# A change to a kernel

A Trainium2 kernel in raw Bass. Each change is traced through the code before it is run; then its result is given, and at the end why.

## The inputs

From the reference program:

~~~python
kernel_name = 'mk_recurrent_d1_jaxref_r4_ec16e7'
~~~

The reference program's inputs, by name, type and shape:

~~~text
L0_attn_x: float32 [8, 512, 512]
L0_attn_Wq: float32 [512, 512]
L0_attn_Wk: float32 [512, 128]
L0_attn_Wv: float32 [512, 128]
L0_attn_Wo: float32 [512, 512]
L0_attn_head_scales: float32 [8]
L0_ffn_gate_w: float32 [8, 512]
L0_ffn_W: float32 [512, 512]
L0_ffn_atoms: float32 [64, 4096]
L0_ffn_expert_atom_weights: float32 [8, 64]
L0_ffn_importance: float32 [8, 4096]
L0_ffn_mask_idx: int32 [4096]
~~~

## The kernel

This version passes the check below. Parts that the changes do not touch are left out, as marked.

~~~python
from contextlib import ExitStack
import concourse.bass as bass
from concourse import mybir
F32 = mybir.dt.float32
F32R = mybir.dt.float32r
BF16 = mybir.dt.bfloat16
I32 = mybir.dt.int32
U32 = mybir.dt.uint32
ALU = mybir.AluOpType
ACT = mybir.ActivationFunctionType
AX = mybir.AxisListType.X
P = 128
B, T, C = 8, 512, 512
NI = T // P
NC = C // P
NT = B * NI
H, KVH, DH = 8, 2, 64
# ... lines 18 to 20 left out
E, A, NS = 8, 64, 4096
NSC = NS // P
TOPK = 2
NJ = (TOPK * B * T + E * (P - 1)) // P
CAP = B * T
# ... lines 26 to 32 left out
GROWS = 72
NG = B * H
J4 = 4
NB = C // J4
OFF = {3: 0, 2: 512, 1: 896, 0: 1152}
TRI = 1280
BANK = {"s3": 0, "s2": 1, "g3": 2, "s01": 0, "g2": 1, "g01": 2}
# ... lines 40 to 43 left out
def tile_at(g, r):
    for i in range(NI):
        n = batch_at(g, r + 2 * i)
        if n is not None:
            return n * NI + i
    return None
R_NORM, R_XT, R_PB, R_ROPE, R_LEAD = -6, -5, -4, -3, -2
R_GEO, R_K0, R_K1, R_MAX, R_CHOICES, R_ROUTE, R_PAIRS = 4, 5, 6, 6, 8, 9, 10
def _step_uses(g):
    uses = []
    if 0 <= g < NG - 2:
        uses += [("qt", g + 2)]
    for v, r in ((0, R_K0), (1, R_K1)):
        n = batch_at(g, r)
        if n is not None:
            uses += [("kh", n, v), ("kl", n, v)]
    n = batch_at(g, R_GEO)
    if n is not None:
        uses += [("tk", n), ("tq", n)]
    if route_at(g) is not None:
        uses += [("route", route_at(g))]
    t = tile_at(g, R_XT)
    if t is not None:
        uses += [("xt", t), ("pa", t)]
    t = tile_at(g, R_PB)
    if t is not None:
        uses += [("pb", t)]
    n = batch_at(g, R_MAX)
    if n is not None:
# ... lines 73 to 76 left out
USES = [("xt", 0), ("xt", 1), ("pa", 0), ("pb", 0), ("xt", 2), ("pa", 1), ("pb", 1), ("xt", 3), ("pa", 2), ("pb", 2),
        ("pa", 3), ("pb", 3)] + [("w", k) for k in range(NC)] \
    + [("tk", 0), ("tq", 0), ("kh", 0, 0), ("kl", 0, 0), ("mm", 0), ("kh", 0, 1), ("kl", 0, 1), ("qt", 0), ("qt", 1)]
for g_ in range(FIRST, NG):
# ... lines 81 to 84 left out
def build(nc, x, Wq, Wk, Wv, Wo, head_scales, gate_w, ffn_W, atoms, expert_atom_weights, importance,
          mask_idx, c_ident, c_rope, c_dirs, c_onehot, c_rows, out):
    xn_d = nc.dram_tensor("xn_d", (B * T, C), F32, kind="Internal").ap()
    ao_d = nc.dram_tensor("ao_d", (B * T, C), F32, kind="Internal").ap()
    key_d = nc.dram_tensor("key_d", (NS,), I32, kind="Internal").ap()
    y_d = nc.dram_tensor("y_d", (NJ * P, C), F32, kind="Internal").ap()
    pair_d = nc.dram_tensor("pair_d", ((E * CT + E) * P, 2), F32, kind="Internal").ap()
    upd_d = nc.dram_tensor("upd_d", (C * NB + P, E * J4), F32, kind="Internal").ap()
    x_f = x.rearrange("b t c -> (b t) c")
    out_f = out.rearrange("b t c -> (b t) c")
    with ExitStack() as ctx:
# ... lines 96 to 104 left out
        before = keep("before", [P, P], BF16)
        rows_f = keep("rows_f", [P, NJ + 2 * E + 3])
        spreads = ExitStack()
        WT = spreads.enter_context(nc.sbuf_tensor("WT", [P, NC, C], F32))
        spreads.close()
        WOH = keep("WOH", [P, NC, C], F32R)
# ... lines 111 to 123 left out
        tokn = keep("tokn", [P, NT])
        LPOS = keep("LPOS", [P, NT, TOPK])
        IX = keep("IX", [P, NT, E], U32)
# ... lines 127 to 129 left out
        DP = whole.enter_context(nc.sbuf_tensor("DP", [P, NC * E * C], F32))
        whole.close()
        DPL = keep("DPL", [P, NC * E * C], F32R)
# ... lines 133 to 138 left out
        EQB = DP[:, 2 * NS:2 * NS + NS // 2].bitcast(BF16)
        SIG = DP[:, 3 * NS:3 * NS + NSC * E]
        WQ = DP[:, NS + NS // 2:2 * NS].rearrange("p (k n) -> p k n", k=NC)
        WKV = DP[:, 4 * NS - NC * 2 * KC:4 * NS].rearrange("p (k n) -> p k n", k=NC)
        QK_AT = 3 * NS + 512
        WEX = DP[:, 4 * NS - P * E:4 * NS].rearrange("p (b e j) -> p b e j", e=E, j=J4)
        SG = [psum(f"sg{k}", [P, 512]) for k in range(3)]
        CB = [psum(f"cb{k}", [P, 512]) for k in range(2)]
        OB = psum("O", [P, 512])
        O = OB[:, 0:NI * DH].rearrange("p (i d) -> p i d", i=NI)
        work = [psum(f"work{k}", [P, 512]) for k in range(2)]
        attn = ExitStack()
        def sb(name, shape, dt=F32):
            return attn.enter_context(nc.sbuf_tensor(name, shape, dt))
        proj = ExitStack()
        top = [0]
        def pb(name, shape, dt=F32):
            n = 1
            for m in shape[1:]:
                n *= m
            top[0] += -(-n * (2 if dt == BF16 else 4) // 32) * 32
            return proj.enter_context(nc.sbuf_tensor(name, shape, dt))
        WXH = pb("WXH", [P, NC, WCOLS], F32R)
        WXL = pb("WXL", [P, NC, WCOLS], F32R)
        rope = pb("rope", [P, 2, NI, DH])
        eaw = pb("eaw", [E, A])
        est = pb("est", [E, 4])
        awT = pb("awT", [A, E])
        idx_col = pb("idx_col", [P, NSC], I32)
        ibits = pb("ibits", [P, 2, NSC], I32)
        fcol = pb("fcol", [P, 4, NSC])
        idx_t = pb("idx_t", [NSC, 3, P], I32)
        UPD = pb("UPD", [P, NSC, E])
# ... lines 172 to 178 stand in the diff
        XTL = [pb(f"XTL{k}", [P, NC, P], F32R) for k in range(2)]
        bst = pb("bst", [P, 6])
        mv = [pb(f"mv{k}", [P, 2]) for k in range(2)]
        veps = [pb(f"veps{k}", [P, 1]) for k in range(2)]
        rstd = [pb(f"rstd{k}", [P, 1]) for k in range(2)]
        rt1 = pb("rt1", [P, H + KVH, DH])
        rt2 = pb("rt2", [P, H + KVH, DH])
        proj.close()
        proj_end = top[0]
        top[0] = 0
        def rb(name, shape, dt=F32):
            n = 1
            for m in shape[1:]:
                n *= m
            top[0] += -(-n * (2 if dt == BF16 else 4) // 32) * 32
            return keep(name, shape, dt)
        OH = rb("OH", [P, NT, TOPK, E])
        cnti = rb("cnti", [P, 2, E], I32)
        padc = rb("padc", [P, 5, E])
        ones_f = rb("ones_f", [P, E])
        ecol = rb("ecol", [P, 4, E])
        ec1 = rb("ec1", [P, 4])
        TIX = rb("TIX", [P, 1], I32)
        posf = rb("posf", [P, NT, TOPK])
        posi = rb("posi", [P, NT, TOPK], I32)
        cmpj = rb("cmpj", [P, NJ, E])
        ejf = rb("ejf", [P, NJ])
        eji = rb("eji", [P, NJ], I32)
        last_heads = ExitStack()
        AOL = last_heads.enter_context(nc.sbuf_tensor("AOL", [P, NI, C], F32))
        last_heads.close()
        WOL = rb("WOL", [P, NC, C], F32R)
        XG = [rb(f"XG{k}", [P, C])[:] for k in range(4)]
        YG = [rb(f"YG{k}", [P, C])[:] for k in range(2)]
# ... lines 213 to 215 left out
        GL = rb("GL", [P, NJ])
        assert top[0] <= proj_end
        FX = [keep(f"FX{k}", [P, C]) for k in range((proj_end - top[0]) // (4 * C))]
        keep("rest_of_proj", [P, (proj_end - top[0]) % (4 * C) // 4])
        maskN = sb("maskN", [P, P], BF16)
        dirs = sb("dirs", [P, 2, H, 3])
        onehot = sb("onehot", [P, H])
        hs = sb("hs", [P, 3, H])
        mhalf = sb("mhalf", [P, 1])
        at = [0]
        def carve(*shape):
            n = 1
            for m in shape:
                n *= m
            at[0] += n
            names = "abcd"[:len(shape)]
            return DP[:, at[0] - n:at[0]].rearrange(f"p ({' '.join(names)}) -> p {' '.join(names)}",
                                                    **dict(zip(names, shape)))
        QHL = [carve(NI, H, 2, DH) for k in range(2)]
        AO = carve(NI, C)
        KHD = carve(NI, KVH, 2, DH)
        KLD = carve(NI, KVH, 2, DH)
        assert at[0] <= 3 * NS
        QK = DP[:, QK_AT:QK_AT + NI * (H + KVH) * DH].rearrange("p (i n) -> p i n", i=NI)
        QR = [sb(f"QR{k}", [P, QC + KC]) for k in range(2)]
        V = sb("V", [P, 3, NI, KVH, DH])
        gt = [sb(f"gt{k}", [P, NI, H, 3]) for k in range(2)]
        TQ = sb("TQ", [P, NI, 24])
        TK = sb("TK", [P, NI, 80])
        QN = sb("QN", [P, NI, 16])
        GX = sb("GX", [P, NI, 16])
        NMG = sb("NMG", [P, 2, NI, H])
# ... lines 248 to 254 stand in the diff
        NM = sb("NM", [P, 2, NI])
        LS = sb("LS", [P, 2, 2, NI])
        RL = sb("RL", [P, 3, 2, NI])
        RR = sb("RR", [P, 2, NI])
        PT = [sb(f"PT{k}", [P, TRI]) for k in range(2)]
        GT = sb("GT", [P, 2, TRI])
        CTS = sb("CTS", [P, 2, TRI])
        attn.close()
        XS = [PT[k // 2][:, k % 2 * C:(k % 2 + 1) * C] for k in range(4)]
        def x_tile(t):
            return XS[t - 2] if 2 <= t < 6 else X[t % 2][:]
        def x_arrived(eng, t):
            if 2 <= t < 6:
                eng.wait_ge(xs_in[t - 2], 16)
            else:
                eng.wait_ge(x_in[t % 2], 16 if t < 2 else 16 * (t // 2 - 1))
        WF = GT[:].rearrange("p a n -> p (a n)")[:, 0:NC * C].rearrange("p (k c) -> p k c", k=NC)
        zsrc = CTS[:].rearrange("p a n -> p (a n)")[:, 0:(E * CT + E) * 2]
        UPX = CTS[:].rearrange("p a n -> p (a n)")[:, 1024:1024 + NSC * 3 * E * J4 // 2].bitcast(BF16) \
            .rearrange("p (n a w) -> p n a w", n=NSC, a=3)
        TB = [work[0], work[1], CB[0], CB[1]]
        YB = [SG[0], SG[1], SG[2], OB]
        PL = cmpj[0:NJ].rearrange("j n e -> j (n e)")[:, 0:2 * P].rearrange("j (p e) -> j p e", e=2)
        experts = ExitStack()
        DPH = experts.enter_context(nc.sbuf_tensor("DPH", [P, NC * E * C], F32R))
        DPHv = DPH[:].rearrange("p (c e b j) -> p c b e j", c=NC, e=E, j=J4)
        experts.close()
        WOR = AOL
        FY = [[keep(f"FY{k}{m}", [P, C]) for m in range(TOPK)] for k in range(FS)]
        FO = [keep(f"FO{k}", [P, C]) for k in range(FS)]
        FA = [keep(f"FA{k}", [P, C])[:] for k in range(AHEAD)]
        keep("rest_of_experts", [P, NC * E * C - 3 * FS * C - AHEAD * C])
        FX += [keep(f"FX{k}", [P, C]) for k in range(len(FX), XS_AHEAD)]
# ... lines 288 to 291 left out
        passed = sem("passed")
        weights_in = sem("weights_in")
# ... lines 294 to 324 left out
        gs_full = sem("gs_full")
# ... lines 326 to 329 left out
        c_made = sem("c_made")
# ... lines 331 to 354 left out
        xg_read = sem("xg_read")
        xgh_made = sem("xgh_made")
        xgt_made = sem("xgt_made")
        dph_made = sem("dph_made")
        dpl_made = sem("dpl_made")
        wo_in = sem("wo_in")
        wo_made = sem("wo_made")
        yg_made = sem("yg_made")
        y_full = sem("y_full")
        y_out = [sem(f"y_out{k}") for k in range(2)]
        fy_in = [sem(f"fy_in{k}") for k in range(FS)]
        fx_in = [sem(f"fx_in{k}") for k in range(XS_AHEAD)]
        fa_in = [sem(f"fa_in{k}") for k in range(4 + AHEAD)]
        s_full = sem("s_full")
        z_made = sem("z_made")
        g_made = sem("g_made")
        sg_made = sem("sg_made")
        fo_made = sem("fo_made")
        out_out = [sem(f"out_out{k}") for k in range(FS)]
        block = ctx.enter_context(nc.Block())
        def head_slot(t):
            return t if t < 4 else 4 + (t - 4) % AHEAD
        def head_rows(t):
            return XG[(NJ + t) % 4] if t < 4 else FA[(t - 4) % AHEAD]
        def work_wait(eng, sems, name):
            eng.wait_ge(sems[WHERE[name] % 2], WHERE[name] // 2 + 1)
        def work_emptied(eng, name):
            eng.wait_ge(work_free[WHERE[name] % 2], WHERE[name] // 2 + 2)
        def wsem(name, sems):
            return sems[WHERE[name] % 2]
        def wbank(name):
            return work[WHERE[name] % 2]
        EXPS = {"s3": 1, "s2": 2, "g3": 3, "s01": 5, "g2": 6, "g01": 8}
# ... lines 388 to 394 stand in the diff
        @block.sync
        def _(sp):
            def load_x(t):
                where = xs_in[t - 2] if 2 <= t < 6 else x_in[t % 2]
                sp.dma_start(x_tile(t), x_f[t * P:(t + 1) * P, :]).then_inc(where, 16)
# ... lines 400 to 406 stand in the diff
            for dst, src in ((WKV[:, :, 0:KC], Wk), (WKV[:, :, KC:2 * KC], Wv)):
                sp.dma_start(dst, src.rearrange("(k p) n -> p k n", p=P)).then_inc(weights_in, 16)
            load_x(2)
            sp.dma_start(rope[:], c_rope.rearrange("p (a i d) -> p a i d", a=2, i=NI)).then_inc(rope_in, 16)
            load_x(3)
            sp.wait_ge(pre["dve"], DVE_KEYS)
            sp.dma_start(key_d.rearrange("(n p) -> n p", p=P), idx_t[:, 2, :]).then_inc(keys_out, 16)
            for dst, src in ((imp_sb, importance), (at_sb, atoms),
                             (rows_f[:], c_rows), (hs[:, 1, :], head_scales.rearrange("(a h) -> a h", a=1).broadcast_to((P, H))),
                             (dirs[:], c_dirs.rearrange("p (a h d) -> p a h d", a=2, h=H)), (onehot[:], c_onehot)):
                sp.dma_start(dst, src).then_inc(consts_in, 16)
            sp.wait_ge(keys_out, 16)
            sp.dma_start(idx_row, key_d.rearrange("(a s) -> a s", a=1).broadcast_to((P, NS))).then_inc(keys_in, 16)
            sp.dma_start(WF[:], ffn_W.rearrange("(k p) c -> p k c", p=P)).then_inc(late_in, 16)
            load_x(4)
            load_x(5)
            def traffic(t):
                row = t * P
                sp.wait_ge(xn_made, t + 1)
                sp.dma_start(xn_d[row:row + P, :], XN[t % 2][:]).then_inc(xn_out[t % 2], 16)
                if 6 <= t + 2 < NT:
                    load_x(t + 2)
            def heads_out(b, half):
                src = AOL[:] if b == B - 1 else AO
                cols = slice(half * (C // 2), (half + 1) * (C // 2))
                sp.wait_ge(ao_made, b * H + (half + 1) * REP)
                sp.dma_start(ao_d[b * T:b * T + T, cols].rearrange("(i p) c -> p i c", p=P), src[:, :, cols]) \
                    .then_inc(ao_out[half], 16)
            for i in range(NI):
                traffic(i)
                if i == 0:
                    sp.wait_ge(zero_made, 1)
                    sp.dma_start(pair_d.rearrange("(p n) e -> p (n e)", p=P), zsrc).then_inc(zeroed, 16)
            for g in range(FIRST, NG - H):
                if g > 0 and g % H == 0:
                    heads_out(g // H - 1, 1)
                t = tile_at(g, R_NORM)
                if t is not None:
# ... lines 445 to 454 left out
            def load_sums(c):
                sp.dma_start(DP[:, c * E * C:(c + 1) * E * C], upd_d[c * P * NB:(c + 1) * P * NB, :]
# ... lines 457 to 459 left out
            for made in (khi_made, qhi_made, klo_made, qlo_made):
                sp.wait_ge(made, NT)
# ... lines 462 to 466 left out
            work_wait(sp, work_full, ("qt", NG - H - 1))
            load_sums(0)
            work_wait(sp, work_full, ("qt", NG - 1))
# ... lines 470 to 490 left out
            for t in range(4, 9):
                load_heads(t)
            for t in range(NT):
                if t + 9 < NT:
                    load_heads(t + 9)
                sp.wait_ge(fo_made, t + 1)
                sp.dma_start(out_f[t * P:(t + 1) * P, :], FO[t % FS][:]).then_inc(out_out[t % FS], 16)
                if t + XS_AHEAD < NT:
                    load_residual(t + XS_AHEAD)
            for k in range(FS):
                sp.wait_ge(out_out[k], 16 * (NT // FS + 1))
        @block.gpsimd
        def _(pool):
            def low(n, i):
                q = QHL[n % 2]
                pool.wait_ge(khi_made, n * NI + (i + 1))
                pool.tensor_tensor(KLD[:, i, :, :, :],
                                   QK[:, i, QC:].rearrange("p (v d) -> p v d", v=KVH).unsqueeze(2)
                                   .broadcast_to((P, KVH, 2, DH)),
                                   KHD[:, i, :, :, :], op=ALU.subtract).then_inc(klo_made, 1)
                pool.wait_ge(qhi_made, n * NI + (i + 1))
                pool.tensor_tensor(q[:, i, :, 1, :], QK[:, i, 0:QC].rearrange("p (h d) -> p h d", h=H),
                                   q[:, i, :, 0, :], op=ALU.subtract).then_inc(qlo_made, 1)
            def inverse_deviation(t):
                pool.wait_ge(stats_made, t + 1)
                pool.tensor_tensor(rstd[t % 2][:], veps[t % 2][:], mhalf[:], op=ALU.pow).then_inc(rstd_made, 1)
            def scatter(c):
                pool.wait_ge(scattered, 16 * c) if c > 0 else pool.wait_ge(spread_out, 16 * SPREADS)
                pool.sem_inc(passed, 1)
                pool.indirect_dma_start(
                    out=upd_d, out_offset=bass.IndirectOffsetOnAxis(ap=DSTI[:, c:c + 1], axis=0),
                    in_=UPDX[:, c, :], in_offset=None, compute_op=ALU.add).then_inc(scattered, 16)
            def one_head_rows(g):
# ... lines 524 to 532 stand in the diff
            pool.memset(before[:], 1.0).then_inc(pre["pool"], 1)
            pool.wait_ge(pre["pool"], 2)
            pool.affine_select(out=maskN[:], in_=maskN[:], compare_op=ALU.is_ge, fill=NEG, base=0,
                               pattern=[[-1, P]], channel_multiplier=1).then_inc(fills, 1)
            pool.affine_select(out=before[:], in_=before[:], compare_op=ALU.is_gt, fill=0.0, base=0,
# ... lines 538 to 544 stand in the diff
            pool.sem_inc(z_made, FS)
            pool.sem_inc(xg_read, 4)
            for t in range(NI):
                inverse_deviation(t)
            for i in range(NI):
                low(0, i)
            one_head_rows(0)
            one_head_rows(1)
            inverse_deviation(NI)
            pool.wait_ge(zeroed, 16)
            pool.wait_ge(pre["dve"], DVE_PLACES)
            def scatter_pairs(b):
                pool.wait_ge(prow_made, b + 1)
                if b > 0:
                    pool.wait_ge(pairs_out, b * (16 * NI * TOPK))
                pool.sem_inc(passed, 1)
                for i in range(NI):
                    for m in range(TOPK):
                        pool.indirect_dma_start(
# ... lines 564 to 577 stand in the diff
                    scatter_pairs(g // H)
            pool.wait_ge(tix_made, 1)
            pool.wait_ge(lists_made, 1)
            pool.wait_ge(pairs_out, 16 * TOPK * NT)
            pool.indirect_dma_start(
                out=PL.rearrange("j p e -> j (p e)"), out_offset=None, in_=pair_d.rearrange("(j p) e -> j (p e)", p=P),
                in_offset=bass.IndirectOffsetOnAxis(ap=TIX[0:NJ, 0:1], axis=0)).then_inc(pairs_in, 16)
            pool.wait_ge(lists_made, LISTS)
            for j in range(NJ):
                pool.wait_ge(xg_read, j + 1)
                pool.sem_inc(passed, 1)
                pool.indirect_dma_start(
                    out=XG[j % 4], out_offset=None, in_=xn_d,
                    in_offset=bass.IndirectOffsetOnAxis(ap=TLI[:, j:j + 1], axis=0)).then_inc(xg_in[j % 4], 16)
            pool.wait_ge(posi_made, 1)
            for k in range(2):
                pool.wait_ge(y_out[k], 16 * ((NJ + 1 - k) // 2 + 1))
            for t in range(NT):
                pool.wait_ge(z_made, t + 1)
                pool.sem_inc(passed, 1)
                for m in range(TOPK):
                    pool.indirect_dma_start(
                        out=FY[t % FS][m][:], out_offset=None, in_=y_d,
                        in_offset=bass.IndirectOffsetOnAxis(ap=posi[:, t, m:m + 1], axis=0)).then_inc(fy_in[t % FS], 16)
        @block.tensor
        def _(pe):
            def tr(dst, src, rows=P):
                return pe.transpose(dst, src, ident[0:rows, 0:rows])
            def transpose_x(t):
                name, i = ("xt", t), t % 2
                pe.wait_ge(xn_made, t + 1)
                work_wait(pe, work_free, name)
                for c in range(NC):
# ... lines 611 to 625 left out
            def project_rest(t):
                project(("pb", t), slice(QC, WCOLS))
# ... lines 628 to 654 left out
                to_rows(("qt", g), lambda i: QHL[n % 2][:, i, h, :, :].rearrange("p a d -> p (a d)"), P)
            def emptied_scores(g, group):
                if group in ("s3", "s2", "g3"):
                    done = (g - 1) * 8 + EXPS[{"s3": "s01", "s2": "g2", "g3": "g01"}[group]]
                else:
                    done = g * 8 + EXPS[{"s01": "s3", "g2": "s2", "g01": "g3"}[group]]
                if done > 0:
                    pe.wait_ge(l_made, done)
            def scores(g, group):
                n, h = g // H, g % H
                v = h // REP
                if group == "s3":
                    work_emptied(pe, ("qt", g))
                    if h % REP == 0:
                        work_emptied(pe, ("kh", n, v))
                        work_emptied(pe, ("kl", n, v))
                emptied_scores(g, group)
                bank = SG[BANK[group]]
                for i, at_ in {"s3": ((3, 0),), "s2": ((2, 0),), "s01": ((1, 0), (0, 2 * P))}[group]:
                    end = at_ + P * (i + 1)
                    q = QT[g % 2][:, i * P:(i + 1) * P]
                    pe.matmul(bank[:, at_:end], q, K1[:, v, 0:end - at_], start=True, stop=False)
                    pe.matmul(bank[:, at_:end], q, K2[:, v, 0:end - at_], start=False, stop=False)
                    last = pe.matmul(bank[:, end - P:end], identb[:], maskN[:], start=False, stop=True)
                last.then_inc(sc_full, 1)
            def rank_one(g, group):
                n, h = g // H, g % H
                if group == "g3":
                    pe.wait_ge(kg_made, g + 1)
                    if h == 0:
                        work_emptied(pe, ("tq", n))
                emptied_scores(g, group)
# ... lines 687 to 693 stand in the diff
            def weight_rows(g, k):
                pe.wait_ge(c_made, g * NI + (1, 2, 4)[k])
                u = g * 3 + k
                if u >= 2:
                    pe.wait_ge(ct_made, u - 1)
                at_ = (OFF[3], OFF[2], OFF[1])[k]
                for j in range((4, 3, 3)[k]):
                    last = tr(CB[u % 2][:, j * P:(j + 1) * P], PT[g % 2][:, at_ + j * P:at_ + (j + 1) * P])
                last.then_inc(ct_full, 1)
            def values(g, i):
                n, h = g // H, g % H
                if i == NI - 1 and g > 0:
                    pe.wait_ge(ao_made, g)
                pe.wait_ge(ct_made, g * 3 + {3: 1, 2: 2, 1: 3, 0: 3}[i])
                for j in range(i + 1):
                    o = OFF[i] + j * P
                    last = pe.matmul(O[:, i, :], CTS[:, g % 2, o:o + P], V[:, n % 3, j, h // REP, :],
                                     start=j == 0, stop=j == i)
                if i == 0:
                    last.then_inc(o_full, 1)
            def route_counts(b):
                name = ("route", b)
                pe.wait_ge(route_cs, b + 1)
                work_wait(pe, work_free, name)
                dst = wbank(name)
                for i in range(NI):
                    for j in range(i):
                        pe.matmul(dst[:, i * E:(i + 1) * E], ones_row[:], CSB[:, j, :], start=j == 0, stop=False)
                    pe.matmul(dst[:, i * E:(i + 1) * E], before[:], CSB[:, i, :], start=i == 0, stop=True)
                for j in range(NI):
                    last = pe.matmul(dst[:, NI * E:(NI + 1) * E], ones_row[:], CSB[:, j, :],
                                     start=j == 0, stop=j == NI - 1)
                last.then_inc(wsem(name, work_full), 1)
# ... lines 727 to 732 left out
            def step(g):
                ahead, now, behind = 0 <= g < NG - 1, g >= 0, g > 0
# ... lines 735 to 745 left out
                if 0 <= g < NG - 2:
# ... lines 747 to 754 left out
                for v, r in ((0, R_K0), (1, R_K1)):
                    n = batch_at(g, r)
                    if n is not None:
                        k_rows(n, v)
                n = batch_at(g, R_GEO)
                if n is not None:
                    geo_rows(n)
                if route_at(g) is not None:
                    route_counts(route_at(g))
                t = tile_at(g, R_XT)
                if t is not None:
# ... lines 766 to 770 left out
                if -1 <= g < NG - 2:
                    scores(g + 2, "s3")
                if t is not None:
                    project_q(t)
                t = tile_at(g, R_PB)
                if t is not None:
                    project_rest(t)
                n = batch_at(g, R_MAX)
                if n is not None:
                    geo_maxima(n)
                if g == NG - 2:
# ... lines 782 to 787 left out
            pe.wait_ge(weights_in, 16 * 4)
            pe.wait_ge(pre["dve"], DVE_SOFTMAX + 1)
            for k in range(NC):
                last = tr(SG[2][:, 64 + k * E:64 + (k + 1) * E], gw[:, k * P:(k + 1) * P], E)
# ... lines 792 to 822 left out
            pe.wait_ge(fills, FILLS)
# ... lines 824 to 845 left out
            for g in range(FIRST, NG):
                step(g)
            for i in (3, 2, 1, 0):
                values(NG - 1, i)
            pe.wait_ge(lists_made, LISTS)
            pe.wait_ge(ct_made, NG * 3)
# ... lines 852 to 891 left out
            pe.wait_ge(l_made, NG * 8)
            pe.wait_ge(ao_made, NG)
# ... lines 894 to 897 left out
            for t in range(NT):
                out_project(t)
                if t + 4 < NT:
                    rows_in(NJ + t + 4)
        @block.scalar
        def _(act):
# ... lines 904 to 914 left out
            def take_rest(t):
                name, n, i = ("pb", t), t // NI, t % NI
# ... lines 917 to 936 left out
            def geo_copies(n):
                rows(("tk", n), KRX[n % 2][:], 80)
                rows(("tq", n), QG[n % 2][0:24, :], 24)
# ... lines 940 to 942 left out
            def exp_scores(g, i):
                act.wait_ge(nm_made, g * NI + {3: 1, 2: 2, 1: 4, 0: 4}[i])
                bank, at_ = {3: (0, 0), 2: (1, 0), 1: (0, 0), 0: (0, 2 * P)}[i]
                w = P * (i + 1)
                act.activation(PT[g % 2][:, OFF[i]:OFF[i] + w], SG[bank][:, at_:at_ + w], ACT.Exp,
                               bias=NM[:, g % 2, i:i + 1], accum_out=LS[:, g % 2, 0, i:i + 1]).then_inc(l_made, 1)
            def exp_rank_one(g, i):
# ... lines 950 to 952 left out
                act.wait_ge(gs_full, g * 3 + {3: 1, 2: 2, 1: 3, 0: 3}[i])
                bank, at_ = {3: (2, 0), 2: (1, 0), 1: (2, 0), 0: (2, 2 * P)}[i]
                w = P * (i + 1)
                act.activation(GT[:, g % 2, OFF[i]:OFF[i] + w], SG[bank][:, at_:at_ + w], ACT.Exp,
                               bias=NMG[:, n % 2, i, h:h + 1], accum_out=LS[:, g % 2, 1, i:i + 1]).then_inc(l_made, 1)
            def take_weights(g, k):
                u = g * 3 + k
                at_, w = ((OFF[3], 512), (OFF[2], 384), (OFF[1], 384))[k]
                act.wait_ge(ct_full, u + 1)
                act.activation(CTS[:, g % 2, at_:at_ + w], CB[u % 2][:, 0:w], ACT.Copy).then_inc(ct_made, 1)
# ... lines 963 to 968 left out
            def step(g):
                ahead, now = 0 <= g < NG - 1, g >= 0
# ... lines 971 to 976 left out
                t = tile_at(g - 1, R_XT)
                if t is not None:
                    take_q(t)
                t = tile_at(g - 1, R_PB)
                if t is not None:
# ... lines 982 to 985 left out
                if 0 <= g < NG - 2:
# ... lines 987 to 991 left out
                for v, r in ((0, R_K0), (1, R_K1)):
                    n = batch_at(g, r)
                    if n is not None:
                        k_copies(n, v)
                n = batch_at(g, R_GEO)
                if n is not None:
                    geo_copies(n)
                t = tile_at(g, R_XT)
                if t is not None:
# ... lines 1001 to 1006 left out
                t = tile_at(g, R_LEAD)
                if t is not None:
                    leading(t // NI, t % NI)
                n = batch_at(g, R_CHOICES)
                if n is not None:
# ... lines 1012 to 1018 left out
            act.wait_ge(weights_in, 16 * 4)
# ... lines 1020 to 1044 left out
            act.wait_ge(fills, FILLS)
# ... lines 1046 to 1059 left out
            for g in range(FIRST, NG):
# ... lines 1061 to 1066 left out
            for e in range(E):
                if e == 0:
                    act.wait_ge(dp_in, 16 * NC)
                    act.wait_ge(ao_made, NG)
# ... lines 1071 to 1081 left out
            for t in range(NT):
                if t + 4 < NT:
# ... lines 1084 to 1087 left out
        def _(dve):
            for s_, n in ((work_free[0], 1), (work_free[1], 1),
                          (xn_out[0], 16), (xn_out[1], 16),                           (yg_made, 4), (y_out[0], 16), (y_out[1], 16), *((o, 16) for o in out_out)):
                dve.sem_inc(s_, n)
# ... lines 1092 to 1096 left out
            def stats(t):
# ... lines 1098 to 1101 left out
                dve.sem_inc(passed, 1)
# ... lines 1103 to 1105 left out
            def normalise(t):
                dve.wait_ge(rstd_made, t + 1)
                dve.wait_ge(xn_out[t % 2], 16 * (t // 2 + 1))
                dve.tensor_scalar(XN[t % 2][:], x_tile(t), mv[t % 2][:, 0:1], rstd[t % 2][:, 0:1],
                                  ALU.subtract, ALU.mult).then_inc(xn_made, 1)
                if t + 1 < NT:
# ... lines 1112 to 1114 left out
            def low_x(t):
                name, i = ("xt", t), t % 2
                dve.wait_ge(xh_made, t + 1)
                dve.tensor_tensor(XTL[i][:].rearrange("p c t -> p (c t)"), wbank(name)[:],
                                  XTH[i][:].bitcast(F32).rearrange("p c t -> p (c t)"),
                                  op=ALU.subtract).then_inc(wsem(name, work_free), 1)
            def rotate(t):
                n, i = t // NI, t % NI
                work_emptied(dve, ("pa", t))
                work_emptied(dve, ("pb", t))
# ... lines 1125 to 1132 left out
                dve.tensor_tensor(rt1[:], qk, table(0, 0, DH), op=ALU.mult).then_inc(rope_parts, 1)
                dve.tensor_tensor(rt2[:, :, 0:HALF], qk[:, :, HALF:DH], table(1, 0, HALF),
                                  op=ALU.mult).then_inc(rope_parts, 1)
                dve.tensor_tensor(rt2[:, :, HALF:DH], qk[:, :, 0:HALF], table(1, HALF, DH),
                                  op=ALU.mult).then_inc(rope_parts, 1)
# ... lines 1138 to 1140 left out
            def geo_columns(n):
                dve.wait_ge(qk_made, n * NI + NI)
                if n == 0:
                    dve.wait_ge(fills, FILLS)
                GA = 9
                q3 = QK[:, :, 0:QC].rearrange("p i (h d) -> p i h d", d=DH)[:, :, :, 0:3]
                dve.tensor_tensor(gt[0][:], q3, dirs[:, 1, :, :].unsqueeze(1).broadcast_to((P, NI, H, 3)),
                                  op=ALU.mult).then_inc(geo_a, 1)
                for v in range(KVH):
                    k3 = QK[:, :, QC + v * DH:QC + v * DH + 3].unsqueeze(2).broadcast_to((P, NI, REP, 3))
                    dve.tensor_tensor(gt[1][:, :, v * REP:(v + 1) * REP, :], k3,
                                      dirs[:, 0, v * REP:(v + 1) * REP, :].unsqueeze(1)
                                      .broadcast_to((P, NI, REP, 3)), op=ALU.mult).then_inc(geo_a, 1)
# ... lines 1154 to 1161 left out
                dve.tensor_scalar(TK[:, :, 72:80], TK[:, :, 64:72], -1.0, None, ALU.mult)
# ... lines 1163 to 1165 left out
                dve.tensor_scalar(QN[:, :, 0:8], QN[:, :, 8:16], -1.0, None, ALU.mult).then_inc(qn_made, 1)
            def geo_extremes(n):
                work_emptied(dve, ("tk", n))
                dve.tensor_tensor_scan(CMX[64:80, :], KRX[n % 2][64:80, :], KRX[n % 2][64:80, :], -3e38, ALU.max, ALU.max) \
                    .then_inc(cum_made, 1)
            def geo_maxima(n):
# ... lines 1172 to 1174 left out
                dve.tensor_tensor(GX[:], wbank(name)[:, 0:NI * 16].rearrange("p (i a) -> p i a", i=NI), QN[:],
                                  op=ALU.mult).then_inc(wsem(name, work_free), 1)
                work_emptied(dve, name)
                dve.tensor_tensor(NMG[:, n % 2, :, :], GX[:, :, 0:8], GX[:, :, 8:16], op=ALU.min).then_inc(nmg_made, 1)
            def row_max(g, i):
                if i != 0:
                    dve.wait_ge(sc_full, g * 3 + {3: 1, 2: 2, 1: 3}[i])
                bank, at_ = {3: (0, 0), 2: (1, 0), 1: (0, 0), 0: (0, 2 * P)}[i]
                dve.tensor_reduce(NM[:, g % 2, i:i + 1], SG[bank][:, at_:at_ + P * (i + 1)], axis=AX, op=ALU.max,
# ... lines 1184 to 1187 left out
            def ratios(g):
                dve.wait_ge(rl_made, g + 1)
                h = g % H
                dve.scalar_tensor_tensor(RR[:, g % 2, :], LS[:, g % 2, 0, :], hs[:, 2, h:h + 1], RL[:, g % 3, 1, :],
                                         ALU.mult, ALU.mult).then_inc(rr_made, 1)
                dve.wait_ge(rr_made, g + 1)
            def combine(g, i):
                cols = slice(OFF[i], OFF[i] + P * (i + 1))
                dve.scalar_tensor_tensor(PT[g % 2][:, cols], GT[:, g % 2, cols], RR[:, g % 2, i:i + 1], PT[g % 2][:, cols],
                                         ALU.mult, ALU.add).then_inc(c_made, 1)
            def take_values(g):
# ... lines 1199 to 1203 left out
                dve.scalar_tensor_tensor(dst[:, :, h * DH:(h + 1) * DH], O, hs[:, 0, h:h + 1],
                                         RL[:, g % 3, 0, :].unsqueeze(2).broadcast_to((P, NI, DH)),
                                         ALU.mult, ALU.mult).then_inc(ao_made, 1)
# ... lines 1207 to 1211 left out
            def choose(n):
                work_emptied(dve, ("pb", n * NI + NI - 1))
                dve.tensor_scalar(LG[:, n % 2, :, :], LG[:, n % 2, :, :], 50.0, -50.0, ALU.min, ALU.max).then_inc(top_made, 1)
                dve.wait_ge(top_made, n * 4 + 1)
                dve.sem_inc(passed, 1)
# ... lines 1217 to 1220 left out
                dve.sem_inc(passed, 1)
# ... lines 1222 to 1225 left out
                at_ = slice(n * NI, n * NI + NI)
                dve.tensor_copy(IX[:, at_, :], IXB[:]).then_inc(top_made, 1)
            enum = rows_f[:, NJ:NJ + E]
            def choices(n):
# ... lines 1230 to 1235 left out
                at_ = slice(n * NI, n * NI + NI)
                dve.tensor_copy(prow[:, n % 2, :, :, 0], tokn[:, at_].unsqueeze(2).broadcast_to((P, NI, TOPK)))
# ... lines 1238 to 1244 left out
            def pair_rows(b):
# ... lines 1246 to 1252 left out
                dve.tensor_tensor(selb[:], OHB[:], PB[:].unsqueeze(2).broadcast_to((P, NI, TOPK, E)),
                                  op=ALU.mult).then_inc(places, 1)
# ... lines 1255 to 1258 left out
                dve.tensor_tensor(row[:, :, 1, 1], gd[:, 1, :], row[:, :, 0, 1], op=ALU.mult).then_inc(places, 1)
                dve.wait_ge(places, b * 7 + 7)
                at_ = slice(b * NI, b * NI + NI)
                dve.tensor_copy(LPOS[:, at_, :], posfb[:])
                dve.tensor_copy(posb[:, b % 2, :, :], posfb[:]).then_inc(prow_made, 1)
            def expert_starts():
                for k in range(2):
                    dve.wait_ge(xn_out[k], 16 * (NT // 2 + 1))
                    dve.wait_ge(x_in[k], 16 * (NT // 2 - 2))
                dve.wait_ge(rstd_made, NT)
# ... lines 1269 to 1275 left out
                route(dve.tensor_tensor_scan(padc[:, 2, :], ones_f[:], padc[:, 1, :], 0.0, ALU.mult, ALU.add))
                route(dve.tensor_tensor(padc[:, 3, :], padc[:, 2, :], padc[:, 1, :], op=ALU.subtract))
                route(dve.tensor_tensor(padc[:, 4, :], padc[:, 3, :], caps, op=ALU.subtract))
            def tile_rows():
# ... lines 1280 to 1284 left out
                route(dve.tensor_tensor(ecol[:, 2, :], ecol[:, 1, :], padc[:, 4, :], op=ALU.mult))
                route(dve.reduce_sum(ec1[:, 2:3], ecol[:, 2, :], AX))
                route(dve.tensor_tensor(ec1[:, 3:4], p128, ec1[:, 2:3], op=ALU.subtract))
                dve.tensor_scalar(TIX[:], ec1[:, 3:4], 1.0 / P, None, ALU.mult).then_inc(tix_made, 1)
# ... lines 1289 to 1293 left out
            def row_choices():
                route(dve.tensor_tensor(OH[:], IX[:, :, 0:TOPK].unsqueeze(3).broadcast_to((P, NT, TOPK, E)),
                                        enum.unsqueeze(1).unsqueeze(1).broadcast_to((P, NT, TOPK, E)),
                                        op=ALU.is_equal))
            def row_offsets():
                route(dve.tensor_tensor(OH[:], OH[:], padc[:, 4, :].unsqueeze(1).unsqueeze(1)
                                        .broadcast_to((P, NT, TOPK, E)), op=ALU.mult))
                route(dve.reduce_sum(posf[:], OH[:], AX))
            def row_places():
                route(dve.tensor_tensor(posf[:], posf[:], LPOS[:], op=ALU.add))
                dve.tensor_copy(posi[:], posf[:]).then_inc(posi_made, 1)
            def take_lists():
                dve.wait_ge(pl_rows, 1)
                dve.tensor_copy(TLI[:], work[0][:, 0:NJ]).then_inc(lists_made, 1)
                dve.tensor_copy(GL[:], work[0][:, 128:128 + NJ]).then_inc(lists_made, 1)
                dve.wait_ge(lists_made, LISTS)
            def heads_step(g):
                b, h = g // H, g % H
                ahead, now, behind = 0 <= g < NG - 1, g >= 0, g > 0
                if g == NG - 1:
                    take_lists()
                if now:
                    inverse_sums(g)
                if ahead:
                    row_max(g + 1, 3)
                if now:
                    ratios(g)
                    combine(g, 3)
                if ahead:
                    row_max(g + 1, 2)
                n = batch_at(g, R_GEO)
                if n is not None:
                    geo_columns(n)
                if now:
                    combine(g, 2)
                if ahead:
                    row_max(g + 1, 1)
                    row_max(g + 1, 0)
                if now:
                    combine(g, 1)
# ... lines 1334 to 1347 stand in the diff
                if g >= 0 and h == R_PAIRS - H:
                    pair_rows(b)
                n = batch_at(g, R_GEO)
                if n is not None:
                    geo_extremes(n)
                n = batch_at(g, R_MAX)
                if n is not None:
                    choose(n)
                    geo_maxima(n)
                n = batch_at(g, R_CHOICES)
                if n is not None:
                    choices(n)
                if b == B - 1:
                    if h == 3:
                        expert_starts()
                        tile_rows()
                        tile_experts()
                    if h == 5:
                        row_choices()
                        row_offsets()
                        row_places()
            dve.wait_ge(early_in, 16 * 3)
            step(dve.tensor_scalar(idx_t[:, 2, :], idx_t[:, 0, :], ~((J4 - 1) * C), None, ALU.bitwise_and))
            step(dve.tensor_copy(idx_t[:, 1, :].bitcast(F32), idx_t[:, 0, :]))
            step(dve.reduce_max(est[:, 0:1], eaw[:], AX))
            step(dve.tensor_scalar(est[:, 1:2], est[:, 0:1], -1.0, None, ALU.mult))
            dve.wait_ge(pre["act"], ACT_SUM)
            step(dve.reciprocal(est[:, 3:4], est[:, 2:3]))
            step(dve.tensor_scalar(eaw[:], eaw[:], est[:, 3:4], None, ALU.mult))
            assert count[0] == DVE_SOFTMAX
            dve.wait_ge(pre["pe"], PE_SLOTS)
            step(dve.tensor_copy(idx_col[:], SG[2][:, 0:NSC]))
            stats(0)
            normalise(0)
            dve.wait_ge(pre["act"], ACT_WEIGHTS)
            step(dve.scalar_tensor_tensor(WXL[:, :, 0:QC], WQ, DH ** -0.5, WXH[:, :, 0:QC].bitcast(F32),
                                          ALU.mult, ALU.subtract))
# ... lines 1385 to 1393 left out
            low_x(0)
            normalise(1)
            low_x(1)
            normalise(2)
            dve.wait_ge(consts_in, 16 * 6)
            step(dve.tensor_scalar(hs[:, 0, :], hs[:, 1, :], -1.0, 1.0, ALU.mult, ALU.add))
            step(dve.tensor_scalar(hs[:, 0, :], hs[:, 0, :], 1e-30, None, ALU.add))
            step(dve.reciprocal(hs[:, 2, :], hs[:, 0, :]))
            step(dve.tensor_tensor(hs[:, 2, :], hs[:, 2, :], hs[:, 1, :], op=ALU.mult))
            low_x(2)
            normalise(3)
            step(dve.tensor_scalar(keyc[:], idx_col[:], ~((J4 - 1) * C), None, ALU.bitwise_and))
# ... lines 1406 to 1411 left out
            step(dve.tensor_scalar(ibits[:, 0, :], idx_col[:], C.bit_length() - 1, J4 - 1,
# ... lines 1413 to 1419 left out
            low_x(3)
            dve.wait_ge(pre["pe"], PE_DELTA)
            step(dve.tensor_tensor(UPD[:].rearrange("p n e -> p (n e)"), SG[1][:, 0:NSC * E], SIG, op=ALU.mult))
# ... lines 1423 to 1427 left out
            step(dve.tensor_tensor(UPX.rearrange("p n a (e j) -> p n (a e) j", j=J4),
                                   UPR[:].rearrange("p n a e -> p n (a e)").unsqueeze(3)
                                   .broadcast_to((P, NSC, 3 * E, J4)),
                                   OH4[:].unsqueeze(2).broadcast_to((P, NSC, 3 * E, J4)), op=ALU.mult))
            assert count[0] == DVE_VALUES
            dve.wait_ge(fills, FILLS)
            step(dve.tensor_tensor(EQB.rearrange("p (n s) -> p n s", n=NSC), EQ.rearrange("p (n s) -> p n s", n=NSC),
                                   before[:].unsqueeze(1).broadcast_to((P, NSC, P)), op=ALU.mult))
# ... lines 1436 to 1443 left out
            step(dve.tensor_scalar(ibits[:, 0, :], idx_col[:], C - 1, NB.bit_length() - 1,
                                   ALU.bitwise_and, ALU.logical_shift_left))
            step(dve.tensor_scalar(ibits[:, 1, :], idx_col[:], (C * J4).bit_length() - 1, None, ALU.logical_shift_right))
            step(dve.tensor_tensor(fcol[:, 0, :], ibits[:, 0, :], ibits[:, 1, :], op=ALU.add))
            step(dve.tensor_scalar(fcol[:, 2, :], fcol[:, 0, :], -1.0, rows_f[:, NJ + E + 1:NJ + E + 2],
                                   ALU.mult, ALU.add))
            dve.wait_ge(pre["pe"], PE_COUNT)
            step(dve.scalar_tensor_tensor(fcol[:, 3, :], SG[1][:, 0:NSC], 1.0, fcol[:, 2, :], ALU.min, ALU.mult))
# ... lines 1452 to 1454 left out
            step(dve.tensor_scalar(tokn[:], rows_f[:, 0:NT], rows_f[:, NJ + E:NJ + E + 1], None, ALU.add))
# ... lines 1456 to 1462 left out
            for g in range(FIRST, NG):
                heads_step(g)
            take_values(NG - 1)
            dve.wait_ge(ao_made, NG)
# ... lines 1467 to 1471 left out
            def gated(j):
                dve.wait_ge(y_full, j + 1)
                dve.wait_ge(y_out[j % 2], 16 * (j // 2 + 1))
                dve.tensor_scalar(YG[j % 2], YB[j % 4][:], GL[:, j:j + 1], None, ALU.mult).then_inc(yg_made, 1)
# ... lines 1476 to 1492 left out
            def finished(t):
# ... lines 1494 to 1496 left out
                dve.tensor_tensor(fo, fo, YB[(NJ + t) % 4][:], op=ALU.mult).then_inc(sg_made, 1)
# ... lines 1498 to 1501 left out
            for t in range(NT):
                if t + 4 < NT:
                    low_columns(NJ + t + 4)
                if t + 1 < NT:
# ... lines 1506 to 1510 left out
def constants():
# ... lines 1512 to 1515 left out
    ang = (np.arange(T, dtype=np.float32)[:, None] * inv[None, :]).astype(np.float64)
# ... lines 1517 to 1522 left out
    onehot = np.zeros((P, H), np.float32)
    for r in list(range(24)) + list(range(64, 72)) + list(range(96, 104)):
        onehot[r, r % 8] = 1.0
# ... lines 1526 to 1529 left out
    rows[:, NJ + E + 1] = C * NB + p
    rows[:, NJ + E + 2:NJ + 2 * E + 2] = CAP * np.arange(E)
    rows[:, NJ + 2 * E + 2] = P * p
    return {"c_ident": np.eye(P, dtype=np.float32), "c_rope": rope, "c_dirs": np.ascontiguousarray(dirs),
            "c_onehot": onehot, "c_rows": rows}
def kernel(**inputs):
# ... lines 1536 to 1544 left out
    args.append(nc.dram_tensor("out_0", (B, T, C), F32, kind="ExternalOutput").ap())
# ... lines 1546 to 1548 left out
~~~

## The check

Each version is built for the chip and then run in the instruction-level simulator with its race detector on. The run must end, and the outputs must be finite and agree with the reference within bounds. A version can fail by a data race, a semaphore race, a deadlock, NaN or inf, wrong values, a read of memory that it has not written, or a refusal by the build. The simulator fills memory that was never written with NaN and refuses most reads of bytes that still belong to an earlier tile. The race detector takes semaphore waits and drains, with what follows from them, as order. Queue order serves between TensorE's matmuls and transposes, except in the row-tile case below; on another engine it does not order a compute instruction's write after an earlier compute instruction's read, whatever the distance. It also counts as data races, when nothing orders them, two engines on one PSUM bank and 32-partition quadrant, reads included; two matmuls from different row tiles of one tiling mode into one bank and quadrant; and two Pool instructions in which different Q7 cores both read or both write the same 16 partitions, the cores being counted from each operand's start partition. A wait on an engine's compute instruction covers its earlier compute instructions. Most reads of SBUF or PSUM bytes last written under another tensor's name are refused, padding included.

## Change 1, to the kernel above

~~~diff
--- before.py
+++ after.py
@@ -172,7 +172,7 @@
         UPR = pb("UPR", [P, NSC, 3, E], BF16)
         OH4 = pb("OH4", [P, NSC, J4], BF16)
         keyc = pb("keyc", [P, NSC], I32)
-        gw = pb("gw", [E, C])
+        KG2 = pb("KG2", [GROWS, T], F32R)
         X = [pb(f"X{k}", [P, C]) for k in range(2)]
         XN = [pb(f"XN{k}", [P, C]) for k in range(2)]
         XTH = [pb(f"XTH{k}", [P, NC, P], F32R) for k in range(2)]
@@ -248,7 +248,8 @@
         KRX = [sb(f"KRX{k}", [80, T]) for k in range(2)]
         CMX = sb("CMX", [80, T])
         QG = [sb(f"QG{k}", [GROWS, T], F32R) for k in range(2)]
-        KG = [sb(f"KG{k}", [GROWS, T], F32R) for k in range(2)]
+        KG = [*(sb(f"KG{k}", [GROWS, T], F32R) for k in range(2)), KG2]
+        gw = KRX[1][0:E, :]
         QT = [sb(f"QT{k}", [P, T], F32R) for k in range(2)]
         K1 = sb("K1", [P, KVH, T], F32R)
         K2 = sb("K2", [P, KVH, T], F32R)
@@ -388,7 +389,7 @@
         DVE_KEYS, DVE_SLOTS, DVE_SOFTMAX, DVE_WEIGHTS, DVE_VALUES, DVE_EARLIER, DVE_PLACES = 1, 2, 6, 12, 28, 31, 38
         ACT_SUM, ACT_AWT, ACT_WEIGHTS, ACT_SIG = 1, 2, 4, 5
         PE_SLOTS, PE_AWT, PE_GATE, PE_IMP, PE_DELTA, PE_SUM, PE_COUNT = 1, 2, 3, 4, 5, 6, 7
-        FILLS = 11
+        FILLS = 12
         SPREADS = NC * NC
         FIRST_SCATTER = SPREADS + 1
         LISTS = 3
@@ -400,7 +401,7 @@
             sp.dma_start(ident[:], c_ident).then_inc(early_in, 16)
             sp.dma_start(idx_t[:, 0, :], mask_idx.rearrange("(n p) -> n p", p=P)).then_inc(early_in, 16)
             load_x(0)
-            sp.dma_start(gw[:], gate_w).then_inc(weights_in, 16)
+            sp.dma_start(gw, gate_w).then_inc(weights_in, 16)
             sp.dma_start(WQ, Wq.rearrange("(k p) n -> p k n", p=P)).then_inc(weights_in, 16)
             load_x(1)
             sp.dma_start(eaw[:], expert_atom_weights).then_inc(early_in, 16)
@@ -524,9 +525,9 @@
                 n, h = g // H, g % H
                 if h == 0:
                     work_emptied(pool, ("tk", n))
-                if g >= 2:
-                    pool.wait_ge(gs_full, (g - 1) * 3)
-                pool.tensor_scalar(KG[g % 2][0:24, :], KRX[n % 2][0:24, :], onehot[0:24, h:h + 1], None, ALU.mult) \
+                if g >= 3:
+                    pool.wait_ge(gs_full, (g - 2) * 3)
+                pool.tensor_scalar(KG[g % 3][0:24, :], KRX[n % 2][0:24, :], onehot[0:24, h:h + 1], None, ALU.mult) \
                     .then_inc(kg_made, 1)
             pool.memset(zsrc, 0.0).then_inc(zero_made, 1)
             pool.memset(maskN[:], 0.0).then_inc(pre["pool"], 1)
@@ -538,7 +539,7 @@
                                pattern=[[1, P]], channel_multiplier=-1).then_inc(fills, 1)
             for dst, value in ((ones_row[:], 1.0), (mhalf[:], -0.5), (TQ[:], 0.0), (TK[:], 0.0),
                                (QG[0][:].bitcast(F32), 0.0), (QG[1][:].bitcast(F32), 0.0),
-                               (KG[0][:].bitcast(F32), 0.0), (KG[1][:].bitcast(F32), 0.0),
+                               (KG[0][:].bitcast(F32), 0.0), (KG[1][:].bitcast(F32), 0.0), (KG[2][:].bitcast(F32), 0.0),
                                (CMX[:], 0.0)):
                 pool.memset(dst, value).then_inc(fills, 1)
             pool.wait_ge(fills, FILLS)
@@ -564,14 +565,17 @@
                             out=pair_d, out_offset=bass.IndirectOffsetOnAxis(ap=posb[:, b % 2, i, m:m + 1], axis=0),
                             in_=prow[:, b % 2, i, m, :], in_offset=None).then_inc(pairs_out, 16)
             for g in range(FIRST, NG):
+                if 0 <= g < NG - 2:
+                    pool.wait_ge(c_made, (g + 1) * NI)
+                    pool.sem_inc(passed, 1)
+                if 0 <= g < NG - 2:
+                    one_head_rows(g + 2)
+                t = tile_at(g - 1, R_NORM)
+                if t is not None and t + 1 < NT:
+                    inverse_deviation(t + 1)
                 t = tile_at(g - 1, R_LEAD)
                 if t is not None:
                     low(t // NI, t % NI)
-                if 0 <= g < NG - 2:
-                    one_head_rows(g + 2)
-                t = tile_at(g, R_NORM)
-                if t is not None and t + 1 < NT:
-                    inverse_deviation(t + 1)
                 if FIRST_SCATTER <= g < FIRST_SCATTER + NSC:
                     scatter(g - FIRST_SCATTER)
                 if g >= 0 and g % H == 3:
@@ -687,7 +691,7 @@
                 bank = SG[BANK[group]]
                 for i, at_ in {"g3": ((3, 0),), "g2": ((2, 0),), "g01": ((1, 0), (0, 2 * P))}[group]:
                     end = at_ + P * (i + 1)
-                    pe.matmul(bank[:, at_:end], QG[n % 2][:, i * P:(i + 1) * P], KG[g % 2][:, 0:end - at_],
+                    pe.matmul(bank[:, at_:end], QG[n % 2][:, i * P:(i + 1) * P], KG[g % 3][:, 0:end - at_],
                               start=True, stop=False)
                     last = pe.matmul(bank[:, end - P:end], identb[:], maskN[:], start=False, stop=True)
                 last.then_inc(gs_full, 1)
@@ -1334,14 +1338,14 @@
                     combine(g, 0)
                 if route_at(g) is not None:
                     take_counts(b)
+                t = tile_at(g, R_XT)
+                if t is not None:
+                    low_x(t)
                 if behind:
                     take_values(g - 1)
                 t = tile_at(g, R_ROPE)
                 if t is not None:
                     rotate(t)
-                t = tile_at(g, R_XT)
-                if t is not None:
-                    low_x(t)
                 t = tile_at(g, R_NORM)
                 if t is not None:
                     normalise(t)
~~~

### Trace

1. The hunks in order.
   - `gw` [8, 512] leaves the proj region and `KG2` [72, 512] F32R takes its place.
   - `KG` becomes three buffers. `gw` becomes `KRX[1][0:E, :]`.
   - `FILLS` goes from 11 to 12.
   - The `gate_w` DMA targets the view.
   - `one_head_rows` uses slot g % 3 and waits `gs_full` (g-1)-wise later: `(g - 2) * 3` from g = 3.
   - One more Pool memset.
   - The Pool loop gains a wait on `c_made` and reorders `one_head_rows`, `inverse_deviation` (one step later) and `low`.
   - `rank_one` reads `KG[g % 3]`.
   - On DVE, `low_x` moves before `take_values` and `rotate`.

2. Space. `gw` held 512 × 4 = 2048 bytes per partition, and `KG2` holds 2048. `proj_end` is unchanged, and no attn tensor is added.

3. `gw` as a view. KRX[1] is F32 [80, 512], so rows 0:8 give [8, 512] starting at partition 0. It is written by `sp.dma_start(gw, gate_w)` under the name KRX1 and read by `tr(SG[2]..., gw[:, k * P:(k + 1) * P], E)` after `weights_in` 64. Does an ACT write of KRX[1] race with those reads? `geo_copies` for n = 1 comes near g = 4. It takes the product of PE's `geo_rows(1)`, issued long after the transposes, and a wait on a PE instruction covers earlier ones. ACT itself waits `weights_in, 16 * 4`. Rows 0:80 are rewritten before Pool reads batch 1, whose h == 0 case waits `work_emptied(pool, ("tk", n))`. No other printed line touches KRX[1] earlier.

4. `FILLS`. Two affine_selects plus ones_row, mhalf, TQ, TK, QG×2, KG×3 and CMX give 2 + 10 = 12. This agrees, and Pool waits for 12 before using KG. `KG[2][:].bitcast(F32)` is the same form as its siblings. The unwritten rows 24 to 71 of KG2 are therefore zeros.

5. Slot reuse. Pool step g writes head g+2 into slot (g+2) % 3, last used by head g-1, and waits `gs_full` for g·3, which is heads 0 to g-1 finished.
   - Head 2: slot 2, no wait, only the memset before it.
   - Head 3: slot 0, waits 3, head 0 done.
   - Head 63: slot 0, waits 183, head 60 done.
   
   PE reads `KG[g % 3]` after `kg_made` g+1. Reader and writer agree.

6. KG2 lives in proj, whose bytes become rb tensors later. Does something write there before head 62 (slot 2), its last reader? Taking WCOLS as 512+128+128+8 = 776 (its line is left out): WXH and WXL end at 24832, rope 26880, eaw/est/awT 27200, idx_col 27328, ibits 27584, fcol 28096, idx_t 29632, UPD 30656, UPR 32192, OH4 32448, keyc 32576. KG2 is 32576 to 34624.

   The rb side with NJ = 71: OH to posi end at 3008, cmpj 5280, ejf/eji 5856, AOL/WOL 14048, XG 22240, YG 26336. The DVE routing writes at g = 59 and 61 stay under 5856, and AOL under 14048, all clear of KG2. Three lines after YG are left out; TLI and presumably the transposed gather tiles stand there.

7. TLI and GL are the first written of the tensors after YG: `take_lists` at DVE g = 63. It waits `pl_rows`, a PE product. The lines raising it are left out, but a block `if g == NG - 2` ends PE's step. `rank_one` for head 62 must precede exps and combines of 62, and every expert tile gather waits `lists_made, LISTS`, which follows `take_lists`. PE completion is in program order (the Trainium skill's TensorE page says matmuls start and complete in order), so `pl_rows` covers head 62's reads. The FX buffers start after GL; with at least four 2 KiB gather tiles plus TLI and GL that is 35104 or more, past 34624. That rests on unseen lines; nothing printed contradicts it.

8. Pool's new wait `c_made, (g + 1) * NI`: can it close a cycle? DVE raises it to 4(g+1) at `combine(g, 0)`. That needs `row_max(g+1, 0)`, hence PE's scores for g+1, and ACT's exps of head g, hence `rank_one(g)`, which needs `one_head_rows(g)` from Pool step g-2. At g = 0 heads 0 and 1 were made before the loop. At g = 61 the wait is 248, met by combine(61, 0), which depends on Pool step 59. Steps 62 and 63 do not wait. No cycle here.

9. The delayed `low` is sharper: at h = 5 Pool runs `low` for tile i = 3 after combine(5, 0), while PE step 5 runs `k_rows(n, 0)`, which needs `klo_made`. Is PE stuck on it before giving the scores that combine needs? Printed PE lines after `k_rows` hold only geo, route, x work and `scores(g + 2, "s3")`, so s2 and s01 of head 6 must be in the lines before `k_rows`. Their bank waits, `l_made` 46 and 49, come from exps that wait for row_max(5, ·), row_max(6, 3) and PE's rank_one(5). DVE reaches combine(5, 0) without Pool step 5. PE waits longer but is released.

10. `inverse_deviation` one step later. normalise(t) runs at DVE steps two apart, beginning at -6 with tile 4, whose rstd is made before the loop. Tile 5's is made in Pool step -5, before DVE step -4 needs it. In the middle: normalise(8) is at step 2, its rstd in Pool step 1 after combine(1, 0), which DVE passes in step 1. `g - 1` reaches every tile. Overwriting rstd[(t+1) % 2] waits `stats_made`, raised after normalise(t), so the previous reader is finished.

11. `low` against later QK writes: the same tile index is rotated eight steps later, after PE has taken klo and qlo and DVE has waited on scores built from them.

12. `low_x` before `take_values(g-1)`. It waits `xh_made`, from ACT after PE's transposes in step g. Does PE need `take_values(g-1)` before that? The only `ao_made` wait in `values` is `ao_made, g` for head g; the tail calls values(NG-1) after the loop, so step g runs values(g-1), which waits for take_values(g-2), in DVE step g-1. No loop. Banks taken before xt are freed by ACT, by `take_counts`, which still stands earlier, or in an earlier DVE step (`geo_maxima`, `low_x`). `XTL[i]` was last read by project_rest(t-2), issued before these transposes, so `xh_made` covers it.

13. Pool operand check: `tensor_scalar` from partitions 0:24 and memset at partition 0 are SBUF only, and all start at partition 0, so cores keep their partitions.

14. Weighing. No fault was found. The riskiest access is KG2 living in recycled proj bytes; `dve.wait_ge(pl_rows, 1)` in `take_lists` closes it for the earliest list writer, with the FX offset resting on unseen lines. The forecast is that the version passes.

Verdict before the run: it passes the check (chance of passing: 79 in 100).

### Result

The version passed the check. It also gave the right result on a Trainium2 chip.

## Why change 1 passed

A near version deadlocked:

~~~text
DeadlockException: Deadlock detected!
simulate(): machine quiescent with 10 timeline(s) still parked — deadlock:
  Core 0: PE waits for PL, PL waits for DVE, DVE waits for PE.
  Core 0: PE is stuck at I-7870 (EventSemaphore, just before kernel.py:609): pairs_in (Sem174) is 0 and must be >= 16. PL I-1407 (DMACopy, kernel.py:586) would add 16, but comes 3 instructions after I-1401, where PL is stuck.
  Core 0: PL is stuck at I-1401 (EventSemaphore, just before kernel.py:586): c_made (Sem153) is 252 and must be >= 256. DVE I-19140 (TensorScalarPtr, kernel.py:1200) would add 1, but comes 5 instructions after I-19132, where DVE is stuck; 3 more instructions would add to it.
[cut]
~~~

From that version to this one:

~~~diff
--- before.py
+++ after.py
@@ -566,5 +566,5 @@
                             in_=prow[:, b % 2, i, m, :], in_offset=None).then_inc(pairs_out, 16)
             for g in range(FIRST, NG):
-                if g >= 0:
+                if 0 <= g < NG - 2:
                     pool.wait_ge(c_made, (g + 1) * NI)
                     pool.sem_inc(passed, 1)
~~~

The easiest place to break was the wait added at the head of the Pool loop, `pool.wait_ge(c_made, (g + 1) * NI)`. Its guard `if 0 <= g < NG - 2` keeps it right: the last wait is at g = 61, for 248. The near version guards with `if g >= 0`, so the step for g = 63 waits for 64 × 4 = 256.

DVE opens head 63 with `take_lists()`, before any `combine(63, ...)`. That call waits on `pl_rows`, which likely is where I-19132 is parked, since the message says only that DVE waits for PE. PE is parked on `pairs_in`, 0 of 16. The gather that raises it is issued after Pool's loop, behind the parked wait I-1401.

The counter stood at 252 = 63 × 4, and the four missing increments are the combines of head 63: I-19140 and three more. So Pool waits for DVE, DVE for PE and PE for Pool. With the guard, Pool leaves the loop without asking for combine(62, 0) or combine(63, 0), and the gather is issued. At g = 62 the wait, for 252, was met even in the near run. The rule comes from the code and the message.

The trace in hindsight. The forecast was right. Step 8 decided it, with "Steps 62 and 63 do not wait", but it never said why the exemption matters: it did not join step 7's `pl_rows` wait at g = 63 to the `pairs_in` gather after Pool's loop. Step 14 ranked KG2's recycled bytes as riskiest instead.

Step 11 is false in "the same tile index is rotated eight steps later": `low` runs two steps after its tile's rotate (R_ROPE is -3; R_LEAD is -2, read at g - 1), so the next rotate comes six steps after `low`. Its reason fails too for tile i = 0: that rotate stands in DVE's step h = 5, while the scores built from what `low` made first meet DVE in `row_max` at h = 7, and `qlo` is first taken for the head prepared at h = 6. The order comes from `qlo_made` and `klo_made` instead: in its left-out lines `rotate` waits for both before it rotates tile i = 0 of a later batch.

Steps 6, 7, 9 and 12 leaned on left-out lines: WCOLS, the tensors after YG, PE's step order. The passing run settles their doubts for the simulator; the correct chip result also stands.

To carry over. When a per-step wait on another engine's progress is added to a loop, check the last trips: whether that engine, before the awaited increment, itself waits for work that this queue issues only after the loop.
